# A change to a kernel

A Trainium2 kernel in Tile for eight cores. Each change is traced through the code before it is run; then its result is given, and at the end why.

## The inputs

From the reference program:

~~~python
kernel_name = 'mk_adj_resnorm_d2_adj_r2_e39ee8'
~~~

The reference program's inputs, by name, type and shape, before any split over the cores:

~~~text
x: bfloat16 [4096, 128]
adj: bfloat16 [4096, 4096]
L0_gnn_d_list: bfloat16 [3, 4096]
L0_gnn_weight: bfloat16 [128, 128]
L0_gnn_filt: bfloat16 [3, 4096]
L0_gnn_bias: bfloat16 [128]
L1_gnn_W_in: bfloat16 [128, 128]
L1_gnn_W_out: bfloat16 [128, 128]
~~~

## The kernel

This version passes the check below.

~~~python
from contextlib import ExitStack
import concourse.bass as bass
from concourse import mybir
from concourse.replica_groups import get_cc_xor_peer_info
from concourse.masks import make_identity
F32 = mybir.dt.float32
BF = mybir.dt.bfloat16
ACTF = mybir.ActivationFunctionType
ALU = mybir.AluOpType
AX = mybir.AxisListType
ET = mybir.EngineType
GROUPS = [list(range(8))]
EPS = 1e-5
def input_shard_spec():
    return {}
def kernel(tc, ins, outs):
    nc = tc.nc
    x, adj = ins["x"], ins["adj"]
    w0, wi, wo = ins["L0_gnn_weight"], ins["L1_gnn_W_in"], ins["L1_gnn_W_out"]
    dl, fl, bias = ins["L0_gnn_d_list"], ins["L0_gnn_filt"], ins["L0_gnn_bias"]
    out = outs[0]
    adj_own = adj.rearrange("(q c b a e) j -> c q b a e j", q=4, c=8, b=2, a=32, e=2)
    x_own = x.rearrange("(q c b a e) f -> c q a b (e f)", q=4, c=8, b=2, a=32, e=2)
    x_all = x.rearrange("(q w a e) f -> q a w (e f)", q=4, w=16, a=32, e=2)
    dl_own = dl.rearrange("r (q c s) -> c (r q) s", q=4, c=8)
    fl_own = fl.rearrange("r (q c s) -> c (r q) s", q=4, c=8)
    out_v = out.rearrange("(q c b a e) f -> b q a c (e f)", q=4, c=8, b=2, a=32, e=2)
    with (
        tc.sbuf_pool(name="sb", bufs=1) as sb,
        tc.sbuf_pool(name="tmp", bufs=3) as tmp,
        tc.psum_pool(name="ps", bufs=1) as ps,
    ):
        def bank(n, shape=(128, 512), dt=F32):
            return ps.tile(list(shape), dt, name=f"bank{n}", tag=f"bank{n}")
        L = [
            [(j0, sb.tile([128, 4, n], BF, name=f"L{k}_{j0}")) for j0, n in cols]
            for k, cols in enumerate([((0, 512), (512, 512))] * 4)
        ]
        fill = sb.tile([128, 512], BF, name="fill")
        AT = sb.tile([128, 16, 16, 32], F32, name="AT")
        AN = [[sb.tile([128, 2, 2048], BF, name=f"AN{h}_{b}") for b in range(2)] for h in range(2)]
        AU = [sb.tile([128, 16, 2, 64, 2], BF, name=f"AU{u}") for u in range(2)]
        X = sb.tile([128, 16, 258], BF, name="X")
        XO = sb.tile([128, 4, 128], BF, name="XO")
        Tm = [sb.tile([128, 128], BF, name=f"Tm{k}") for k in range(4)]
        Tall = [sb.tile([128, 8, 128], BF, name=f"Tall{k}") for k in range(4)]
        X1b = [sb.tile([128, 130], BF, name=f"X1b{k}") for k in range(4)]
        X1T = [sb.tile([128, 2, 128], BF, name=f"X1T{h}") for h in range(2)]
        Ym = [sb.tile([128, 2, 128], BF, name=f"Ym{h}") for h in range(2)]
        Yall = [sb.tile([128, 8, 2, 128], BF, name=f"Yall{h}") for h in range(2)]
        Qp = [sb.tile([128, 8, 128], BF, name=f"Qp{q}") for q in range(4)]
        Qall = [sb.tile([128, 8, 128], BF, name=f"Qall{q}") for q in range(4)]
        QT = sb.tile([128, 4, 4, 32], BF, name="QT")
        W0 = sb.tile([128, 128], BF, name="W0")
        WI = sb.tile([128, 128], BF, name="WI")
        WO = sb.tile([128, 130], BF, name="WO")
        wo_in = sb.tile([128, 128], BF, name="wo_in")
        shift = sb.tile([128, 128], BF, name="shift")
        BI = sb.tile([1, 128], BF, name="BI")
        last_row = sb.tile([128, 1], F32, name="last_row")
        ones1 = sb.tile([1, 128], BF, name="ones1")
        ones12 = sb.tile([12, 1], F32, name="ones12")
        ident = sb.tile([128, 128], BF, name="ident")
        D = sb.tile([12, 128], BF, name="D")
        FL = sb.tile([12, 128], BF, name="FL")
        V = sb.tile([12, 128], F32, name="V")
        V2 = sb.tile([12, 2, 2, 4, 32], F32, name="V2")
        M4 = sb.tile([12, 4], F32, name="M4")
        S = sb.tile([128, 4], F32, name="S")
        G = [sb.tile([128, 256], BF, name=f"G{h}") for h in range(2)]
        RD = [sb.tile([128, 128 if k < 2 else 320], BF, name=f"RD{k}") for k in range(4)]
        kd = sb.tile([128, 4, 128], BF, name="kd")
        eps = sb.tile([128, 1], F32, name="eps")
        dmy = sb.tile([128, 1], F32, name="dmy")
        dg = sb.tile([128, 4, 2], F32, name="dg")
        rowdeg = sb.tile([128, 4], F32, name="rowdeg")
        epsd = sb.tile([128, 4], F32, name="epsd")
        rcd = sb.tile([128, 4], F32, name="rcd")
        FA = sb.tile([128, 2, 128], BF, name="FA")
        FB = [sb.tile([128, 128], BF, name=f"FB{u}") for u in range(2)]
        FA_all = sb.tile([128, 8, 2, 128], BF, name="FA_all")
        FB_all = [sb.tile([64, 8, 2, 128], BF, name=f"FB_all{u}") for u in range(2)]
        epsu = sb.tile([128, 2], F32, name="epsu")
        ATb = AT[:].rearrange("p w k c -> p w (k c)").bitcast(BF).rearrange("p w (i e) -> p w e i", e=2)
        def safe_deg(dst, deg):
            n = deg.shape[-1]
            z = tmp.tile([128, n], F32, name=f"z{n}")
            nc.vector.tensor_scalar(out=z[:], in0=deg, scalar1=0.0, scalar2=None, op0=ALU.is_le)
            nc.vector.scalar_tensor_tensor(out=dst, in0=deg, scalar=0.0, in1=z[:], op0=ALU.max, op1=ALU.add)
        def layernorm(srcs, dsts, eps_of, on_act, before_act=None):
            n = len(srcs)
            st = [tmp.tile([128, 6], F32, name=f"st{m}") for m in range(n)]
            mv = [tmp.tile([128, 2], F32, name=f"mv{m}") for m in range(n)]
            sd = [tmp.tile([128, 1], F32, name=f"sd{m}") for m in range(n)]
            rs = [tmp.tile([128, 1], F32, name=f"rs{m}") for m in range(n)]
            nm = tmp.tile([128, 1], F32, name="nm")
            for m in range(n):
                nc.vector.bn_stats(out=st[m][:], in_=srcs[m])
                nc.vector.bn_aggr(out=mv[m][:], in_=st[m][:])
                nc.scalar.activation(out=sd[m][:], in_=mv[m][:, 1:2], func=ACTF.Sqrt, bias=eps_of[m])
            for m in range(n):
                nc.vector.reciprocal(out=rs[m][:], in_=sd[m][:])
                if m in on_act:
                    nc.vector.scalar_tensor_tensor(
                        out=nm[:], in0=mv[m][:, 0:1], scalar=-1.0, in1=rs[m][:], op0=ALU.mult, op1=ALU.mult
                    )
                    if before_act:
                        before_act()
                    nc.scalar.activation(
                        out=dsts[m], in_=srcs[m], func=ACTF.Identity, scale=rs[m][:], bias=nm[:]
                    )
                else:
                    nc.vector.tensor_scalar(
                        out=dsts[m],
                        in0=srcs[m],
                        scalar1=mv[m][:, 0:1],
                        scalar2=rs[m][:],
                        op0=ALU.subtract,
                        op1=ALU.mult,
                    )
        with ExitStack() as stack:
            stack.enter_context(
                tc.manual_schedule(engines={ET.PE, ET.DVE, ET.Activation, ET.SP, ET.Pool})
            )
            nc.vector.memset(X[:, :, 0:1], 1.0)
            nc.vector.memset(X[:, :, 257:258], 1.0)
            nc.vector.memset(eps[:], EPS)
            for q in range(2):
                nc.scalar.dma_start(out=X[32 * q : 32 * q + 32, :, 1:257], in_=x_all[q])
            nc.gpsimd.memset(fill[:], 0.0)
            for t in (FA_all, *FB_all):
                nc.vector.memset(t[:], 0.0)
            cc = stack.enter_context(
                tc.collective(
                    replica_groups=GROUPS,
                    shared_outs=[t[:] for t in (*Tall, *Yall, *Qall, FA_all, *FB_all)],
                    sems=14,
                )
            )
            sems = cc.sems
            n_sent = [0]
            def send(dst, src, **pattern):
                sem = sems[n_sent[0]]
                n_sent[0] += 1
                inc = cc.remote_dma_broadcast_einops(dst[:], src, remote_sem=sem, **pattern)
                cc.wait_inc(sem, inc, acquire=[dst[:]])
            def keep_warm(n, b, cols=512):
                junk = bank(b)
                for _ in range(n):
                    nc.tensor.matmul(junk[:, 0:cols], lhsT=fill[:, 0:128], rhs=fill[:, 0:cols], start=True, stop=True)
            def to_rank0(arm, r):
                chip = arm.logical - arm.logical % 8
                return get_cc_xor_peer_info(chip + r, r, node_id_4=arm.node_id_4)
            def gather(parts):
                mine = sems[n_sent[0] : n_sent[0] + len(parts)]
                n_sent[0] += len(parts)
                for arm in tc.SwitchCoreId([ET.Pool]):
                    me = arm.logical % 8
                    peer = to_rank0(arm, me)
                    for (dst, moves), sem in zip(parts, mine):
                        for to, src in moves(me):
                            cc.remote_dma(
                                to,
                                src,
                                remote_sem=sem,
                                pid=peer.peer_pid,
                                routing_id=peer.peer_routing_id,
                                dma_engine_mask=peer.peer_dma_mask,
                            )
                    if me == 0:
                        inc = sum(to_rank0(arm, r).peer_dma_mask.bit_count() for r in range(8))
                        for (dst, moves), sem in zip(parts, mine):
                            cc.wait_inc(sem, inc * len(moves(0)), acquire=[dst[:]])
            pid_s = nc.sync.partition_id()
            nc.sync.dma_start(out=D[:], in_=dl_own[bass.ds(pid_s, 1)].rearrange("o r s -> (o r) s"))
            nc.sync.dma_start(out=FL[:], in_=fl_own[bass.ds(pid_s, 1)].rearrange("o r s -> (o r) s"))
            def load_cols(k):
                for g, (j0, tile) in enumerate(L[k]):
                    n = tile.shape[-1]
                    for q in range(4):
                        nc.sync.dma_start(
                            out=tile[32 * q : 32 * q + 32, :, :],
                            in_=adj_own[bass.ds(pid_s, 1), :, k // 2, :, k % 2, 1024 * q + j0 : 1024 * q + j0 + n].rearrange(
                                "o q a j -> a (o q) j"
                            ),
                        )
                    if k == 0 and g == 0:
                        for q in (2, 3):
                            nc.sync.dma_start(out=X[32 * q : 32 * q + 32, :, 1:257], in_=x_all[q])
            load_cols(0)
            nc.scalar.activation(out=dmy[:], in_=eps[:], func=ACTF.Sqrt, bias=eps[:])
            for k in (1, 2, 3):
                load_cols(k)
            def load_rows(h, b, q):
                nc.sync.dma_start(
                    out=AN[h][b][32 * q : 32 * q + 32, :, :],
                    in_=adj_own[bass.ds(pid_s, 1), q, b, :, :, 2048 * h : 2048 * h + 2048].rearrange(
                        "o a e j -> (o a) e j"
                    ),
                )
            for q in range(4):
                load_rows(0, 0, q)
            make_identity(nc, ident[:])
            pid_g = nc.gpsimd.partition_id()
            nc.gpsimd.dma_start(out=BI[:], in_=bias[:].unsqueeze(0))
            nc.gpsimd.tensor_copy(
                out=XO[:].rearrange("p (b e) f -> p b (e f)", b=2), in_=X[:, bass.ds(2 * pid_g, 2), 1:257]
            )
            nc.vector.memset(ones1[:], 1.0)
            for k in (2, 3):
                nc.vector.memset(RD[k][:], 0.0)
            nc.vector.memset(ones12[:], 1.0)
            for k in range(4):
                nc.vector.memset(X1b[k][:, 0:1], 1.0)
            nc.vector.tensor_reduce(
                out=M4[:], in_=ident[0:12, 0:12].rearrange("p (r q) -> p q r", r=3), axis=AX.X, op=ALU.add
            )
            keep_warm(12, 4)
            keep_warm(4, 4)
            ups = [None, None]
            n_mm = [0, 0]
            def pass2(k, lo, hi, cores=range(8)):
                h = lo // 256
                if ups[h] is None:
                    ups[h] = bank(2 + 2 * h, (128, 256))
                for c in cores:
                    nc.tensor.matmul(
                        ups[h][:, lo - 256 * h : hi - 256 * h],
                        lhsT=Tall[k][:, c, :],
                        rhs=ATb[:, 2 * c + k // 2, k % 2, lo:hi],
                        start=(n_mm[h] == 0),
                        stop=(k == 3 and c == 7),
                        skip_group_check=True,
                    )
                    n_mm[h] += 1
            def pass1(k, acc, w0, w1):
                for w in range(w0, w1):
                    for e in range(2):
                        nc.tensor.matmul(
                            acc[:, e : e + 129],
                            lhsT=ATb[:, w, e, 128 * k : 128 * k + 128],
                            rhs=X[:, w, 129 * e : 129 * e + 129],
                            skip_group_check=True,
                            start=(w == 0 and e == 0),
                            stop=(w == 15 and e == 1),
                        )
            def col_slice(k, j0):
                at, tile = [t for t in L[k] if t[0] <= j0][-1]
                return tile[:, :, j0 - at : j0 - at + 256]
            def row_scale_inputs():
                nc.vector.tensor_tensor(out=V[:], in0=D[:], in1=D[:], op=ALU.mult)
                nc.vector.tensor_tensor(out=V[:], in0=V[:], in1=FL[:], op=ALU.mult)
                for q in range(4):
                    nc.vector.tensor_scalar(
                        out=V2[:, :, :, q, :],
                        in0=V[:].rearrange("p (b a e) -> p b e a", b=2, e=2),
                        scalar1=M4[:, q : q + 1],
                        scalar2=None,
                        op0=ALU.mult,
                    )
            def row_scale():
                sps = bank(2, (128, 4))
                for k in range(4):
                    nc.tensor.matmul(
                        sps[:, k : k + 1],
                        lhsT=V2[:, k // 2, k % 2].rearrange("p q a -> p (q a)"),
                        rhs=ones12[:],
                        start=True,
                        stop=True,
                    )
                nc.scalar.copy(out=S[:], in_=sps[:])
            acc = None
            zps = [bank(n, (128, 128)) for n in (3, 5, 6, 7)]
            for k in range(4):
                for wq in range(4):
                    nc.vector.transpose(
                        out=AT[:, 4 * wq : 4 * wq + 4, 4 * k : 4 * k + 4, :].rearrange("p w k c -> p k w c"),
                        in_=col_slice(k, 256 * wq)
                        .bitcast(F32)
                        .rearrange("p q (w a) -> p q w a", a=32),
                    )
                    if k == 0 and wq == 1:
                        row_scale_inputs()
                acc = bank(k % 2)
                if k == 0:
                    pass1(k, acc, 0, 8)
                    keep_warm(1, 4)
                    row_scale()
                    for m in range(4):
                        nc.tensor.matmul(zps[m][:], lhsT=ident[:], rhs=XO[:, m, :], start=True, stop=False)
                    pass1(k, acc, 8, 16)
                elif k == 1:
                    pass1(k, acc, 0, 8)
                    keep_warm(1, 4, 256)
                    pass1(k, acc, 8, 16)
                elif k == 2:
                    pass2(0, 0, 256)
                    pass1(k, acc, 0, 8)
                    pass2(0, 256, 384, range(4))
                    pass1(k, acc, 8, 12)
                    pass2(1, 0, 256, range(2))
                    pass1(k, acc, 12, 16)
                else:
                    pass2(0, 256, 384, range(4, 8))
                    pass2(1, 0, 256, range(2, 8))
                    pass2(1, 256, 384, range(4))
                    pass1(k, acc, 0, 8)
                    pass2(1, 256, 384, range(4, 6))
                    pass1(k, acc, 8, 12)
                    pass1(k, acc, 12, 16)
                if k == 0:
                    for m in range(4):
                        nc.tensor.matmul(zps[m][:], lhsT=ones1[:], rhs=BI[:], start=False, stop=False)
                nc.scalar.activation(out=Tm[k][:], in_=acc[:, 1:129], func=ACTF.Copy, scale=S[:, k : k + 1])
                send(Tall[k], Tm[k][:], repeat="R p f -> S p R f")
                nc.scalar.copy(out=dg[:, k, :], in_=acc[:, 0:258].rearrange("p (t s) -> p s t", s=129)[:, 0, :])
            nc.gpsimd.dma_start(out=WI[:], in_=wi[:, :])
            def regroup(u, part, n):
                ws = slice(16 // n * part, 16 // n * part + 16 // n)
                nc.vector.tensor_copy(
                    out=AU[u][:, ws].rearrange("p w k i e -> p w k (i e)"),
                    in_=AT[:, ws, 8:16, :]
                    .rearrange("p w (k v h) c -> p w k v (h c)", k=2, v=2)[:, :, :, u, :]
                    .bitcast(BF),
                )
            regroup(0, 0, 2)
            nc.vector.tensor_copy(out=AN[0][1][0:32, 0, 0:1], in_=AU[0][0:32, 0, 0, 0, 0:1])
            for q in range(4):
                load_rows(0, 1, q)
                if q == 0:
                    nc.sync.dma_start(out=W0[:], in_=w0[:, :])
            for b in range(2):
                for q in range(4):
                    load_rows(1, b, q)
            pass2(1, 256, 384, range(6, 8))
            pass2(0, 384, 512)
            pass2(2, 0, 256)
            pass2(1, 384, 512, range(5))
            pass2(3, 0, 256)
            def evac_update(h):
                nc.scalar.copy(out=G[h][:], in_=ups[h][:])
            def add_update(h):
                for m in range(2):
                    nc.tensor.matmul(
                        zps[2 * h + m][:], lhsT=G[h][:, 128 * m : 128 * m + 128], rhs=W0[:], start=False, stop=True
                    )
            def x1(h, before_act=None):
                layernorm(
                    [zps[2 * h + m][:] for m in range(2)], [X1b[2 * h + m][:, 1:129] for m in range(2)], [eps[:]] * 2, (1,), before_act
                )
            for u, part in ((0, 1), (1, 0), (1, 1)):
                regroup(u, part, 2)
            nc.vector.tensor_copy(out=last_row[:], in_=ident[:, 127:128])
            nc.vector.memset(shift[:, 0:1], 0.0)
            nc.vector.tensor_scalar(
                out=shift[:, 1:128], in0=ident[:, 0:127], scalar1=last_row[:], scalar2=None, op0=ALU.subtract
            )
            evac_update(0)
            pass2(1, 384, 512, range(5, 8))
            pass2(2, 256, 512, range(2))
            add_update(0)
            pass2(2, 256, 512, range(2, 8))
            pass2(3, 256, 512)
            x1(0, lambda: evac_update(1))
            U = {}
            unit_bank = (0, 1, 2, 5, 4, 6, 0, 1)
            def p3out(us, ks):
                for k in ks:
                    for u in us:
                        if k == 0:
                            U[u] = bank(unit_bank[u])
                        nc.tensor.matmul(
                            U[u][:],
                            lhsT=X1b[k][:, 0:128],
                            rhs=AN[u // 4][k // 2][:, k % 2, 512 * (u % 4) : 512 * (u % 4) + 512].rearrange(
                                "p (c a e) -> p c e a", a=32, e=2
                            ),
                            start=(k == 0),
                            stop=(k == 3),
                        )
            def p3out_send(q):
                for m in range(2):
                    (nc.vector.tensor_copy if m and q < 3 else nc.scalar.copy)(
                        out=Qp[q][:, 4 * m : 4 * m + 4, :], in_=U[2 * q + m][:].rearrange("p (c j) -> p c j", c=4)
                    )
                send(Qall[q], Qp[q][:], rearrange="R p S f -> S p R f")
            def y_transpose(h):
                tp = bank(3 + 4 * h, (128, 2, 128), BF)
                for m in range(2):
                    nc.tensor.transpose(tp[:, m, :], X1b[2 * h + m][:, 1:129], ident[:])
                (nc.vector.tensor_copy if h else nc.scalar.copy)(out=X1T[h][:], in_=tp[:])
            def y_mul(h):
                yp = bank(3 + 4 * h, (128, 2, 128))
                for m in range(2):
                    nc.tensor.matmul(yp[:, m, :], lhsT=X1T[h][:, m, :], rhs=WI[:], start=True, stop=True)
                (nc.vector.tensor_copy if h else nc.scalar.copy)(out=Ym[h][:], in_=yp[:])
            def y_send(h):
                send(Yall[h], Ym[h][:], repeat="R p k f -> S p R k f")
            def qsum(q, k0=0, k1=4):
                cols = slice(32 * k0, 32 * k1)
                n = 32 * (k1 - k0)
                t4 = tmp.tile([128, 4, n], BF, name=f"t4_{n}")
                t2 = tmp.tile([128, 2, n], BF, name=f"t2_{n}")
                nc.vector.tensor_tensor(out=t4[:], in0=Qall[q][:, 0:4, cols], in1=Qall[q][:, 4:8, cols], op=ALU.add)
                nc.vector.tensor_tensor(out=t2[:], in0=t4[:, 0:2], in1=t4[:, 2:4], op=ALU.add)
                nc.vector.tensor_tensor(
                    out=QT[:, k0:k1, q, :],
                    in0=t2[:, 0].rearrange("p (k a) -> p k a", a=32),
                    in1=t2[:, 1].rearrange("p (k a) -> p k a", a=32),
                    op=ALU.add,
                )
            p3out((0, 1), (0,))
            add_update(1)
            x1(1)
            dgs = tmp.tile([128, 4], F32, name="dgs")
            nc.vector.tensor_reduce(out=dgs[:], in_=dg[:], axis=AX.X, op=ALU.add)
            safe_deg(rowdeg[:], dgs[:])
            nc.vector.scalar_tensor_tensor(
                out=epsd[:], in0=rowdeg[:], scalar=EPS, in1=rowdeg[:], op0=ALU.mult, op1=ALU.mult
            )
            for u in range(2):
                for e in range(2):
                    nc.sync.dma_start(
                        out=epsu[64 * e : 64 * e + 64, u : u + 1], in_=epsd[64 * u : 64 * u + 64, 2 + e : 3 + e]
                    )
            p3out((2, 3), (0,))
            p3out((0, 1, 2, 3), (1,))
            y_transpose(0)
            p3out((0, 1, 2, 3), (2,))
            y_mul(0)
            y_transpose(1)
            p3out((0, 1), (3,))
            p3out_send(0)
            y_send(0)
            p3out((2, 3), (3,))
            p3out_send(1)
            nc.gpsimd.dma_start(out=wo_in[:], in_=wo[:, :])
            y_mul(1)
            p3out((4, 5), (0,))
            y_send(1)
            p3out((6, 7), (0,))
            p3out((4, 5, 6, 7), (1,))
            qsum(0)
            nc.gpsimd.tensor_copy(out=WO[:, 128:129], in_=ident[:, 0:1])
            for u in range(4, 8):
                p3out((u,), (2, 3))
                if u % 2:
                    p3out_send(u // 2)
            for k in range(4):
                if k < 2:
                    dst, src = RD[k][:], ident[:]
                else:
                    dst = RD[k][:, 64:320].rearrange("p (u v) -> p u v", u=2)[:, :, 0:64]
                    src = ident[:].rearrange("p (u v) -> p u v", u=2)
                nc.scalar.activation(out=dst, in_=src, func=ACTF.Copy, scale=rowdeg[:, k : k + 1])
            ops = {}
            def part_out(k0):
                ops[k0] = ops[k0 + 1] = bank((4, 1)[k0 // 2], (128, 2, 129))
                for k in (k0, k0 + 1):
                    nc.tensor.matmul(
                        ops[k][:, k - k0, :],
                        lhsT=QT[:, k].rearrange("f q a -> f (q a)"),
                        rhs=WO[:, 0:129],
                        start=True,
                        stop=True,
                    )
            def col_degrees():
                deg = [ops[k0][:, :, 128] for k0 in (0, 2)]
                z, g = ([tmp.tile([128, 2], F32, name=f"c{v}{m}") for m in range(2)] for v in "zg")
                for m in range(2):
                    nc.vector.tensor_scalar(out=z[m][:], in0=deg[m], scalar1=0.0, scalar2=None, op0=ALU.is_le)
                for m in range(2):
                    nc.vector.scalar_tensor_tensor(
                        out=g[m][:], in0=deg[m], scalar=0.0, in1=z[m][:], op0=ALU.max, op1=ALU.add
                    )
                for m in range(2):
                    nc.vector.reciprocal(out=rcd[:, 2 * m : 2 * m + 2], in_=g[m][:])
            accs = [None] * 4
            n_in = [0] * 4
            def own_rows(k, w, e):
                if k < 2:
                    return ATb[:, w, e, 128 * k : 128 * k + 128]
                return AU[k - 2][:].rearrange("p w k i e -> p w e (k i)")[:, w, e, :]
            def p3in(k, k2s, cores=range(8)):
                if accs[k] is None:
                    accs[k] = bank((2, 5, 3, 7)[k], (128, 128))
                for k2 in k2s:
                    for c in cores:
                        nc.tensor.matmul(
                            accs[k][:],
                            lhsT=own_rows(k, 2 * c + k2 // 2, k2 % 2),
                            rhs=Yall[k2 // 2][:, c, k2 % 2, :],
                            start=(n_in[k] == 0),
                            stop=(n_in[k] == 32),
                            skip_group_check=True,
                        )
                        n_in[k] += 1
            def p3in_rest(k):
                n_in[k] += 1
                last = n_in[k] == 33
                for e in (0, 1) if k > 1 else (0,):
                    u = 192 if k == 3 else 64
                    nc.tensor.matmul(
                        accs[k][:],
                        lhsT=RD[2 + e][:, u - 64 * e : u - 64 * e + 128] if k > 1 else RD[k][:],
                        rhs=kd[:, 2 + e if k > 1 else k, :],
                        start=False,
                        stop=last and (k < 2 or e == 1),
                        skip_group_check=True,
                    )
            def kd_sum(k):
                nc.vector.scalar_tensor_tensor(
                    out=kd[:, k, :],
                    in0=ops[k][:, k % 2, 0:128],
                    scalar=rcd[:, k : k + 1],
                    in1=X1b[k][:, 1:129],
                    op0=ALU.mult,
                    op1=ALU.add,
                )
            ln = {}
            def ln_stats(k):
                st = tmp.tile([128, 6], F32, name="fst")
                mv = tmp.tile([128, 2], F32, name="fmv")
                sd = tmp.tile([128, 1], F32, name="fsd")
                rs = tmp.tile([128, 1], F32, name="frs")
                ln[k] = st, mv, sd, rs
                nc.vector.bn_stats(out=st[:], in_=accs[k][:])
            def ln_sd(k):
                st, mv, sd, rs = ln[k]
                nc.vector.bn_aggr(out=mv[:], in_=st[:])
                nc.scalar.activation(out=sd[:], in_=mv[:, 1:2], func=ACTF.Sqrt, bias=(epsd[:, k : k + 1] if k < 2 else epsu[:, k - 2 : k - 1]))
            def ln_recip(k):
                st, mv, sd, rs = ln[k]
                nc.vector.reciprocal(out=rs[:], in_=sd[:])
            def ln_apply(k, on_act):
                st, mv, sd, rs = ln[k]
                dst = FA[:, k, :] if k < 2 else FB[k - 2][:]
                if on_act:
                    nm = tmp.tile([128, 1], F32, name="fnm")
                    nc.vector.scalar_tensor_tensor(
                        out=nm[:], in0=mv[:, 0:1], scalar=-1.0, in1=rs[:], op0=ALU.mult, op1=ALU.mult
                    )
                    nc.scalar.activation(out=dst, in_=accs[k][:], func=ACTF.Identity, scale=rs[:], bias=nm[:])
                else:
                    nc.vector.tensor_scalar(
                        out=dst, in0=accs[k][:], scalar1=mv[:, 0:1], scalar2=rs[:], op0=ALU.subtract, op1=ALU.mult
                    )
            qsum(1)
            qsum(2)
            qsum(3)
            p3in(0, (0, 1))
            p3in(1, (0, 1))
            p3in(0, (2, 3))
            wps = bank(6, (128, 128))
            nc.tensor.matmul(wps[:], lhsT=shift[:], rhs=wo_in[:], start=True, stop=True)
            nc.scalar.copy(out=WO[:, 0:128], in_=wps[:])
            p3in(1, (2, 3))
            part_out(0)
            part_out(2)
            col_degrees()
            p3in(2, (0, 1))
            p3in(2, (2,), range(4))
            kd_sum(0)
            kd_sum(1)
            p3in_rest(0)
            p3in_rest(1)
            p3in(2, (2,), range(4, 8))
            p3in(2, (3,))
            kd_sum(2)
            ln_stats(0)
            ln_stats(1)
            ln_sd(0)
            ln_sd(1)
            kd_sum(3)
            p3in(3, (0,))
            p3in_rest(2)
            p3in(3, (1, 2))
            p3in_rest(3)
            p3in(3, (3,))
            ln_recip(0)
            ln_recip(1)
            ln_apply(0, True)
            ln_apply(1, False)
            ln_stats(2)
            ln_sd(2)
            ln_recip(2)
            ln_apply(2, False)
            ln_stats(3)
            ln_sd(3)
            ln_recip(3)
            ln_apply(3, False)
            def unit_moves(u):
                return lambda me: [(FB_all[u][:, me, e, :], FB[u][64 * e : 64 * e + 64, :]) for e in range(2)]
            gather([(FA_all, lambda me: [(FA_all[:, me], FA[:])])])
            gather([(FB_all[u], unit_moves(u)) for u in range(2)])
            for h, q, src in [(0, q, FA_all[32 * q : 32 * q + 32]) for q in range(4)] + [
                (1, q, FB_all[q // 2][32 * (q % 2) : 32 * (q % 2) + 32]) for q in range(4)
            ]:
                (nc.scalar if h and q % 2 else nc.sync).dma_start(
                    out=out_v[h, q], in_=src.rearrange("p c e f -> p c (e f)")
                )
~~~

## The check

Each version is built for the chip and then run in the instruction-level simulator with its race detector on. The run must end, and the outputs must be finite and agree with the reference within bounds. A version can fail by a data race, a semaphore race, a deadlock, NaN or inf, wrong values, a read of memory that it has not written, or a refusal by the build. The simulator fills memory that was never written with NaN and refuses most reads of bytes that still belong to an earlier tile. Tile gives a tile its slot at its first write; tiles of one tag take their slots in the order in which the code first writes them, while other ready work may be reordered; a deadlock over slots is found when the kernel is built.

## Change 1, to the kernel above

~~~diff
--- before.py
+++ after.py
@@ -38,7 +38,7 @@
         ]
         fill = sb.tile([128, 512], BF, name="fill")
         AT = sb.tile([128, 16, 16, 32], F32, name="AT")
-        AN = [[sb.tile([128, 2, 2048], BF, name=f"AN{h}_{b}") for b in range(2)] for h in range(2)]
+        AN = [[sb.tile([128, 2, 512], BF, name=f"AN{u}_{b}") for b in range(2)] for u in range(8)]
         AU = [sb.tile([128, 16, 2, 64, 2], BF, name=f"AU{u}") for u in range(2)]
         X = sb.tile([128, 16, 258], BF, name="X")
         XO = sb.tile([128, 4, 128], BF, name="XO")
@@ -191,15 +191,15 @@
             nc.scalar.activation(out=dmy[:], in_=eps[:], func=ACTF.Sqrt, bias=eps[:])
             for k in (1, 2, 3):
                 load_cols(k)
-            def load_rows(h, b, q):
+            def load_rows(u, b):
                 nc.sync.dma_start(
-                    out=AN[h][b][32 * q : 32 * q + 32, :, :],
-                    in_=adj_own[bass.ds(pid_s, 1), q, b, :, :, 2048 * h : 2048 * h + 2048].rearrange(
-                        "o a e j -> (o a) e j"
+                    out=AN[u][b][:],
+                    in_=adj_own[bass.ds(pid_s, 1), :, b, :, :, 512 * u : 512 * u + 512].rearrange(
+                        "o q a e j -> (o q) a e j"
                     ),
                 )
-            for q in range(4):
-                load_rows(0, 0, q)
+            for u in range(4):
+                load_rows(u, 0)
             make_identity(nc, ident[:])
             pid_g = nc.gpsimd.partition_id()
             nc.gpsimd.dma_start(out=BI[:], in_=bias[:].unsqueeze(0))
@@ -324,14 +324,11 @@
                     .bitcast(BF),
                 )
             regroup(0, 0, 2)
-            nc.vector.tensor_copy(out=AN[0][1][0:32, 0, 0:1], in_=AU[0][0:32, 0, 0, 0, 0:1])
-            for q in range(4):
-                load_rows(0, 1, q)
-                if q == 0:
+            nc.vector.tensor_copy(out=AN[0][1][:, 0, 0:1], in_=AU[0][:, 0, 0, 0, 0:1])
+            for u, b in [(u, 1) for u in range(4)] + [(u, b) for b in range(2) for u in range(4, 8)]:
+                load_rows(u, b)
+                if (u, b) == (0, 1):
                     nc.sync.dma_start(out=W0[:], in_=w0[:, :])
-            for b in range(2):
-                for q in range(4):
-                    load_rows(1, b, q)
             pass2(1, 256, 384, range(6, 8))
             pass2(0, 384, 512)
             pass2(2, 0, 256)
@@ -357,9 +354,9 @@
             )
             evac_update(0)
             pass2(1, 384, 512, range(5, 8))
-            pass2(2, 256, 512, range(2))
+            pass2(2, 256, 512, range(3))
             add_update(0)
-            pass2(2, 256, 512, range(2, 8))
+            pass2(2, 256, 512, range(3, 8))
             pass2(3, 256, 512)
             x1(0, lambda: evac_update(1))
             U = {}
@@ -372,7 +369,7 @@
                         nc.tensor.matmul(
                             U[u][:],
                             lhsT=X1b[k][:, 0:128],
-                            rhs=AN[u // 4][k // 2][:, k % 2, 512 * (u % 4) : 512 * (u % 4) + 512].rearrange(
+                            rhs=AN[u][k // 2][:, k % 2, :].rearrange(
                                 "p (c a e) -> p c e a", a=32, e=2
                             ),
                             start=(k == 0),
@@ -409,7 +406,7 @@
                     in1=t2[:, 1].rearrange("p (k a) -> p k a", a=32),
                     op=ALU.add,
                 )
-            p3out((0, 1), (0,))
+            p3out((0, 1, 2), (0,))
             add_update(1)
             x1(1)
             dgs = tmp.tile([128, 4], F32, name="dgs")
@@ -423,7 +420,7 @@
                     nc.sync.dma_start(
                         out=epsu[64 * e : 64 * e + 64, u : u + 1], in_=epsd[64 * u : 64 * u + 64, 2 + e : 3 + e]
                     )
-            p3out((2, 3), (0,))
+            p3out((3,), (0,))
             p3out((0, 1, 2, 3), (1,))
             y_transpose(0)
             p3out((0, 1, 2, 3), (2,))
@@ -567,21 +564,20 @@
             p3in(2, (2,), range(4, 8))
             p3in(2, (3,))
             kd_sum(2)
+            kd_sum(3)
             ln_stats(0)
             ln_stats(1)
             ln_sd(0)
             ln_sd(1)
-            kd_sum(3)
-            p3in(3, (0,))
             p3in_rest(2)
-            p3in(3, (1, 2))
+            p3in(3, (0, 1, 2))
             p3in_rest(3)
             p3in(3, (3,))
+            ln_stats(2)
             ln_recip(0)
             ln_recip(1)
             ln_apply(0, True)
             ln_apply(1, False)
-            ln_stats(2)
             ln_sd(2)
             ln_recip(2)
             ln_apply(2, False)
~~~

### Trace

1. Hunks in order.
 - AN: 2×2 tiles of [128, 2, 2048] become 8×2 tiles of [128, 2, 512], names `AN{u}_{b}`.
 - `load_rows(u, b)`: one DMA for all 128 partitions and 512 columns, replacing one DMA per quadrant and 2048 columns; the first four loads become u = 0..3, b = 0.
 - The marker copy into `AN[0][1]` covers 128 partitions instead of 32; the later loads follow a (u, b) list; W0 still follows the first.
 - `pass2(2, 256, 512, ...)` splits at core 3 instead of 2 around `add_update(0)`.
 - `p3out` reads `AN[u][k // 2][:, k % 2, :]`.
 - Unit 2's k = 0 matmul (bank 2) moves ahead of `add_update(1)`.
 - `kd_sum(3)` moves before `ln_stats(0)`; `p3in(3, (0,))` (bank 7) moves after `p3in_rest(2)`; `ln_stats(2)` moves before `ln_recip(0)` (tags fst, fmv, fsd, frs).

2. AN space. Old: 4 tiles × 2 × 2048 × 2 B = 32768 B per partition. New: 16 × 2 × 512 × 2 B = 32768 B. The names run from AN0_0 to AN7_1 and are distinct, so in a pool with `bufs=1` no two share a slot. No growth.

3. Does the new DMA address the same elements? `adj_own` is "c q b a e j"; fixing b and taking one core gives [1, 4, 32, 2, 512], rearranged to [4, 32, 2, 512]. The flattened order is q, a, e, j. The destination [128, 2, 512] flattens as p, e, j, so p = 32q + a, the partition the old code named with `32 * q : 32 * q + 32`. For u = 0 the columns are 0..511, for u = 3 they are 1536..2047, for u = 7 they are 3584..4095. Old unit 7 read half 1 at offset 1536, which is column 2048 + 1536 = 3584. Same data, in bounds.

4. Is a 4-D source against a 3-D destination legal? Both have 131072 elements. q steps 8·2·32·2 = 1024 rows while 32 a-steps of 2 rows span 64, so (q a) cannot fold into one dim on the DRAM side. The other `dma_start` calls printed here have equal shapes on both sides, so they give no precedent. The Trainium skill's DMA page describes a DMA whose two sides carry their own access patterns, and mentions measured transfers with the two sides' dims split differently; the engine count is taken from each pattern's slowest dim (4 and 128, so k = 4). The SBUF side here steps partitions only in dim 0, which satisfies the rule about non-leading dims. Runs are 1024 B; 256 over 4 engines is far below 65,535. Whether the builder compares shapes dim by dim is not printed. This remains a risk, not a finding.

5. Slicing `(o q)` with o of size 1: the old `(o a)` had the same non-uniform pairing (o steps 128 rows, 32 a-steps span 64), and `load_cols` uses `a (o q) j` already. Closed.

6. Marker copy. `AN[0][1][:, 0, 0:1]` is [128, 1], and `AU[0][:, 0, 0, 0, 0:1]` is [128, 1]. `regroup(0, 0, 2)` writes AU[0] w 0..7 on all partitions first, so w = 0 is written. The DMA `load_rows(0, 1)` then overwrites the tile whole; Tile orders that write after the copy, and the SP queue issues the others behind it. The DMA does not feed the copy, so there is no cycle.

7. Are all 16 tiles loaded before p3out reads them? First calls: (0..3, 0). List: (0..3, 1), then (4..7, 0), then (4..7, 1). That is 16 tiles, each once. `p3out` for u = 2, k = 0 reads AN[2][0], among the first four; u = 7, k = 3 reads AN[7][1][:, 1]. Shape [128, 512] splits as c = 8, a = 32, e = 2, as before.

8. `pass2(2, 256, 512)`: cores 0..2 then 3..7, all eight once, bank 4. `stop` still falls at k = 3, c = 7. `add_update(0)` reads G[0], evacuated before either part, and writes banks 3 and 5, not bank 4. Accumulation is untouched.

9. Unit 2 early. `U[2] = bank(2)`; the prior tile of tag bank2 is `ups[0]`. Its last matmul is in `pass2(3, 0, 256)` and its reader is `evac_update(0)`, both before `add_update(0)`. Could PE wait on something behind it? Its operands X1b[0] and AN[2][0] come from `x1(0)` and the SP queue; x1(0) needs `add_update(0)` and the ACT evacuation of ups[1], which needs only earlier pass2 matmuls. No cycle. Unit 3 still starts bank 5 after x1(0)'s read of zps[1]. Units 0..3 each get k = 0 exactly once, so each `start` comes first.

10. `kd_sum(3)` reads ops[3] (bank 1, from `part_out(2)`), rcd (from `col_degrees`) and X1b[3]; all are earlier. `p3in_rest(2)` reads kd[:, 2] and kd[:, 3]; both sums precede it in the new order. DVE does not wait on a later PE item here: ln_stats(0) and (1) need p3in_rest(0) and (1), issued before.

11. Counters for accs[3]: `p3in(3, (0, 1, 2))` takes n_in 0..23 with `start` at 0; `p3in_rest(3)` makes it 25, so `last` is False; `p3in(3, (3,))` runs n_in 25..32, with `stop` at 32. For accs[2]: 16 + 4 + 4 + 8 = 32, rest makes 33, stop at e = 1. Correct. Bank 7's previous user, y_mul(1), was read on DVE long before.

12. `ln_stats(2)` on DVE before `ln_recip(0)`: it waits for `p3in_rest(2)`, which needs kd_sum(2) and kd_sum(3), already ahead on DVE. Does tag fst overflow? Three slots hold k = 0, 1, 2; k = 3 reuses slot 0 after `bn_aggr` in ln_sd(0). frs for k = 3 waits for ln_apply(0), which precedes it. ln_recip(0) needs ln_sd(0) on ACT, whose bn_aggr is earlier on DVE. No slot cycle.

13. Weighing: the arithmetic, slots, banks and queue order all close. The riskiest new access is `out=AN[u][b][:]` from a [4, 32, 2, 512] source; the flat order match p = 32q + a closes the addressing, and the remaining doubt is a shape refusal at build. The forecast is a pass, with H as the likeliest alternative.

Verdict before the run: it passes the check (chance of passing: 81 in 100).

### Result

The version passed the check.

## Why change 1 passed

A near version read memory that it had not written, or went out of bounds:

~~~text
concourse.bass_interp.WorkerFailure: Worker process crashed during simulation: 1 (exit code 1), 2 (exit code 1), 3 (exit code 1), 4 (exit code 1), 5 (exit code 1), 6 (exit code 1), 7 (exit code 1), 8 (exit code 1)
Worker 1 raised ValueError: AN0_0_113: access pattern [[32768, 4], [512, 64], [1, 512]] at element offset 0, with 2-byte elements, spans bytes [0, 65536) of each partition, counted from the tensor's first byte there, but the tensor's bytes there are [0, 2048). On trn2 a run past the end does not wrap into the next partition: it lands on whatever is allocated after the tensor in the same one. Keep the access inside the tensor, or allocate one tensor that covers the whole range
[cut]
~~~

From that version to this one:

~~~diff
--- before.py
+++ after.py
@@ -194,5 +194,5 @@
             def load_rows(u, b):
                 nc.sync.dma_start(
-                    out=AN[u][b][:].rearrange("(q a) e j -> q a e j", q=4),
+                    out=AN[u][b][:],
                     in_=adj_own[bass.ds(pid_s, 1), :, b, :, :, 512 * u : 512 * u + 512].rearrange(
                         "o q a e j -> (o q) a e j"
~~~

The riskiest access is the SBUF side of `load_rows`, one DMA filling all 128 partitions of `AN[u][b]` from a source of shape [4, 32, 2, 512]. `out=AN[u][b][:]` keeps the tile's own shape, so its leading dim walks all 128 partitions and each partition receives 2 × 512 elements, 2048 bytes. Both sides hold 131072 elements and are matched in flat order, so partition 32q + a gets the row pair of quadrant q and index a.

The near version wrote `out=AN[u][b][:].rearrange("(q a) e j -> q a e j", q=4)`. Its message prints [[32768, 4], [512, 64], [1, 512]]: a row is 1024 elements, so the leading step is 32 partitions, four times. The `a` steps of one whole row merged with `e` into 64 steps of 512, all counted inside one partition: 64 × 512 × 2 = 65536 bytes against 2048.

The message says that a run past the end does not wrap into the next partition, and the Trainium skill's DMA page gives the rule behind it: the partition comes from dim 0 only, and later steps run inside that partition's row. There the skill reports such a DMA as building, running and landing in unrelated bytes on trn2; the near version itself was not run on a chip. The source could keep its split because it is DRAM.

The trace in hindsight. The forecast was right. Step 4 decided it: the SBUF side "steps partitions only in dim 0", joined with step 3's flat order p = 32q + a. Step 4 left open "Whether the builder compares shapes dim by dim"; the pass shows that a 4-D source into a 3-D destination of equal element count is accepted here. The transfers it cited as having dims split differently were DRAM to DRAM, so they did not cover this load. The final step's remaining doubt about a refusal at build is settled by the same result. The engine count k = 4 in step 4 is not tested by this result.

To carry over. When several per-quadrant loads are merged into one DMA, check that the SBUF side still walks every partition in its leading dim; a split of the partition axis for the sake of matching ranks belongs on the DRAM side only.
